# A change to a kernel

A Trainium2 kernel in raw Bass. Each change is traced through the code before it is run; then its result is given, and at the end why.

## The inputs

From the reference program:

~~~python
kernel_name = 'mk_decoder_preln_d2_seqx_r8_c795b5'
~~~

The reference program's inputs, by name, type and shape:

~~~text
x: float32 [4, 256, 256]
ctx_512: float32 [4, 512, 64]
L0_attn_q1_w: float32 [256, 256]
L0_attn_k1_w: float32 [256, 256]
L0_attn_q2_w: float32 [256, 256]
L0_attn_k2_w: float32 [256, 256]
L0_attn_v_w: float32 [256, 256]
L0_attn_o_w: float32 [256, 256]
L0_attn_lambda_param: float32 [16]
L0_xattn_Wq: float32 [2048, 256]
L0_xattn_w_kc_q: float32 [16, 128, 192]
L0_xattn_w_kc_kv: float32 [16, 128, 64]
L0_xattn_W_qr: float32 [16, 192, 64]
L0_xattn_W_kr: float32 [16, 64, 64]
L0_xattn_Wo: float32 [256, 2048]
L0_ffn_gate_weight: float32 [64, 256]
L0_ffn_inv_mapping: int32 [8, 8]
L0_ffn_mask_up_W: float32 [8, 256, 8]
L0_ffn_gate_W: float32 [8, 176, 256]
L0_ffn_gate_qa: float32 [8, 8, 8, 256]
L0_ffn_gate_qb: float32 [8, 8, 176, 8]
L0_ffn_gate_scale: float32 [8, 176]
L0_ffn_up_W: float32 [8, 176, 256]
L0_ffn_up_qa: float32 [8, 8, 8, 256]
L0_ffn_up_qb: float32 [8, 8, 176, 8]
L0_ffn_up_scale: float32 [8, 176]
L0_ffn_down_W: float32 [8, 256, 176]
L0_ffn_down_qa: float32 [8, 8, 8, 176]
L0_ffn_down_qb: float32 [8, 8, 256, 8]
L0_ffn_down_scale: float32 [8, 256]
L0_ffn_sh_gate_W: float32 [352, 256]
L0_ffn_sh_up_W: float32 [352, 256]
L0_ffn_sh_down_W: float32 [256, 352]
L1_attn_W_in: float32 [1024, 256]
L1_attn_conv_w: float32 [512, 1, 4]
L1_attn_conv_b: float32 [512]
L1_attn_W_out: float32 [256, 512]
L1_attn_W_mlp1: float32 [1024, 256]
L1_attn_W_mlp2: float32 [256, 1024]
L1_xattn_Wq: float32 [2048, 256]
L1_xattn_w_kc_q: float32 [16, 128, 192]
L1_xattn_w_kc_kv: float32 [16, 128, 64]
L1_xattn_W_qr: float32 [16, 192, 64]
L1_xattn_W_kr: float32 [16, 64, 64]
L1_xattn_Wo: float32 [256, 2048]
L1_ffn_w_gate: float32 [704, 256]
L1_ffn_w_up: float32 [704, 256]
L1_ffn_w_down: float32 [256, 704]
L1_ffn_up_reorder_index: int32 [256]
L1_ffn_down_reorder_index: int32 [704]
~~~

## The kernel

This version passes the check below. Parts that the changes do not touch are left out, as marked.

~~~python
from contextlib import ExitStack
import concourse.bass as bass
from concourse import mybir
P = 128
NB, S, D = 4, 256, 256
T = NB * S
TB = S // P
NT = T // P
KD = D // P
H = 16
HD = D // H
LC = 512
LT = LC // P
DC, DCQ, R, KH = 64, 192, 64, 128
QH = DCQ // 2
EPS = 1e-5
DI, TAPS, MLP = 512, 4, 1024
XPAD = S + TAPS - 1
FI = 704
FC = (FI + P - 1) // P
FH = FI // 2
# ... lines 22 to 26 left out
NX, NE, MK, MR, MI, TOPK = 64, 8, 8, 8, 176, 6
# ... lines 28 to 37 left out
PLACE = {e: i for i, e in enumerate(ORDER)}
# ... lines 39 to 56 left out
    n = 1
    for d in dims:
        n *= d
    ap = region[base:base + rows, start:start + n // 2].bitcast(dt)
    names = ["a", "b", "c", "d"][:len(dims)]
    if len(dims) > 1:
        ap = ap.rearrange(f"p ({' '.join(names)}) -> p {' '.join(names)}",
                          **dict(zip(names[1:], dims[1:])))
    return ap
def schedule():
    ev = []
    add = lambda *e: ev.append(e)
    n = NB * H
    def folds(layer, c, part):
        if part == 0:
            add("fold_n", layer, c)
        elif part == 1 and layer == 0:
            add("fold_l", c)
        elif part == 2 and layer == 0:
            add("fold_z", c)
        elif part in (1, 2):
            add("fold_y", c, part - 1)
# ... lines 79 to 89 stand in the diff
        if 3 <= i < n + 3:
            add("a_turn", i - 3)
        if i < n:
            add("a_exp", i)
        if 2 <= i <= n + 1:
            add("a_mix", i - 2)
        if 1 <= i <= n:
            add("a_inverse", i - 1)
            add("a_scale", i - 1)
        if i >= 7 and (i - 7) % 4 == 0:
            add("a_heads", (i - 7) // 4)
# ... lines 101 to 109 stand in the diff
                add("a_v", b + 1)
        if i < n and i % 4 < 2 and i // 4 + 1 < n // 4:
            add(("a_q", "a_k")[i % 4], i // 4 + 1)
        if i < NB:
            add("rope", i)
        if i < n and at in FOLDS_AT:
            folds(0, b, FOLDS_AT.index(at))
    forward = {}
    def tokens(b, first):
        steps = [(k, ("f_quant", b, k)) for k in range(3)] + [(3, ("f_xt", b)), (4, ("f_sel", b))]
        for t in range(TB):
            m = TB * b + t
            steps += [(5 + 4 * t + k, e) for k, e in (
                (0, ("f_g", m, 0)), (0, ("f_g", m, 1)), (1, ("f_u", m, 0)), (1, ("f_u", m, 1)), (1, ("f_silu", m)),
                (2, ("f_product", m)), (3, ("f_scale", m)), (4, ("f_rescale", m)), (5, ("f_exponent", m)),
                (6, ("f_sum", m)), (7, ("f_round", m)), (8, ("f_t", m)), (9, ("f_y", m)), (10, ("f_add", m)))]
# ... lines 126 to 132 stand in the diff
            b, g = divmod(p, H // 2)
            if L == 0:
                add("x_q", b, g)
            else:
                add("r_g", b, g, 0)
                if p >= 1:
                    add("r_q", *divmod(p - 1, H // 2))
                add("r_g", b, g, 1)
        ahead = AHEAD[L]
        add("xt", "BE"[L], 0)
# ... lines 143 to 149 stand in the diff
                add("x_scores", L, i)
            if 3 <= i < n + 3:
                add("x_turn", L, i - 3, 0)
                add("x_turn", L, i - 3, 1)
            if i < n:
                add("x_exp", L, i)
            if 1 <= i <= n:
                add("x_norm", L, i - 1)
            if i >= 6 and i % 2 == 0 and i - 6 < n:
                add("x_heads", L, (i - 6) // 2)
            p = i // 2 + ahead
            b, g = divmod(p, H // 2)
            if L == 0 and i % 2 == 1 and p < n // 2:
                add("x_q", b, g)
            if L == 1 and i % 2 == 1 and p <= n // 2:
                if p < n // 2:
                    add("r_g", b, g, 0)
                add("r_q", *divmod(p - 1, H // 2))
            if L == 1 and i % 2 == 0 and ahead < p <= n // 2:
                add("r_g", *divmod(p - 1, H // 2), 1)
            if i >= 21 and (i - 21) % H == 0:
                add("x_out", L, (i - 21) // H, 0)
# ... lines 172 to 177 stand in the diff
                for e in gating((i - 22) // H).get((i - 22) % H, ()):
                    add(*e)
            if L == 1:
# ... lines 181 to 187 stand in the diff
    shared = [("m_sg", 0), ("m_su", 0), ("m_sg", 1), ("m_su", 1), ("m_sy", 0), ("m_sg", 2), ("m_su", 2), ("m_sy", 1),
              ("m_sg", 3), ("m_su", 3), ("m_sy", 2), ("m_sy", 3)]
    after = {1: last[0:1], 2: last[1:2], 3: last[2:4], 5: last[4:5], 6: last[5:7], 9: last[7:8]}
    for k, e in enumerate(shared):
        add(*e)
# ... lines 193 to 203 stand in the diff
    for what, first in ((0, 0), (1, 2), (2, 4), (3, 11)):
        for c in range(FC):
            prepare[first + c // 3].append(("w_fetch", what, c))
    rest = [("w_dmax",), ("w_dall",)] + [("w_quant", 2, p) for p in range(4)]
    for k, e in enumerate(rest):
        prepare[5 + k].append(e)
    for a in range(2):
        rest = [("w_quant", a, p) for p in range(6)] + [("w_turn", a), ("w_gather", a, 0), ("w_gather", a, 1),
                                                        ("w_row", a)]
        for k, e in enumerate(rest):
            prepare[11 + 10 * a + k].append(e)
    for i in range(len(m) + 5):
        if i < len(m):
            if m[i][1] == 0:
                add("m_wx", m[i][0])
            add("m_xe", *m[i])
        if 1 <= i <= len(m):
            add("m_a", *m[i - 1])
        if 2 <= i <= len(m) + 1:
            add("m_g", *m[i - 2])
        if i >= 4 and i % 2 == 0 and i - 4 < len(m):
            add("m_a2", *m[i - 4])
# ... lines 226 to 245 stand in the diff
        else:
            add(*e)
    latent(1)
# ... lines 249 to 255 stand in the diff
    return ev
PE_STEPS = {"xt", "a_q", "a_k", "a_v", "a_scores", "a_turn", "a_heads", "a_out",
            "kv_turn", "fold_n", "fold_l", "fold_z", "fold_y", "fold_u",
            "m_gate", "m_wdt", "m_flat", "m_wt", "m_sg", "m_su", "m_sy", "m_wx", "m_xe", "m_a", "m_g", "m_a2",
            "m_y", "d_x", "d_z", "d_out", "d_m1", "d_m2",
            "w_count", "w_turn", "w_gather", "w_row", "f_xt", "f_sel", "f_g", "f_u", "f_t", "f_y",
            "x_q", "x_scores", "x_turn", "x_heads", "x_out", "r_g", "r_q"}
WIDE, TURN, HEADS, QUERIES, ANY = (0, 2), (2, 2), (4, 1), (5, 1), (6, 4)
RINGS = {n: ring for ring, names in (
    (WIDE, ("a_scores", "x_scores", "fold_y", "w_turn", "w_gather", "w_row")),
    (HEADS, ("a_heads", "x_heads")),
    (QUERIES, ("a_q", "a_k", "x_q", "r_g"))) for n in names}
SLOTS = 10
def area(s):
    if s < 2:
        return s, 0
    if s < 6:
        return s // 2 + 1, 512 * (s % 2)
    return s - 6, 0
def decoder(nc, d, out):
    steps = schedule()
    slot_of, use_of = {}, {}
    used = {ring: 0 for ring in (WIDE, TURN, HEADS, QUERIES, ANY)}
    switch = {}
    last, attention = [{}, {}], True
    for e in steps:
        if e[0] in PE_STEPS:
            if e in (("m_sg", 0), ("xt", "E", 0)):
                attention = e[0] == "xt"
                switch[e] = list(last[attention].values())
            if e[0] == "f_xt" and e[1] == NB - 1:
                attention = False
                switch[e] = list(last[attention].values())
            ring = RINGS.get(e[0], TURN) if attention else ANY
            first, size = ring
            slot_of[e], use_of[e] = first + used[ring] % size, used[ring] // size
# ... lines 292 to 297 stand in the diff
            return ctx.enter_context(nc.sbuf_tensor(name, shape, dt))
        def sem(name):
            return ctx.enter_context(nc.semaphore(name))
        X = sb("X", [P, NT, D])
        XN = sb("XN", [P, NT, D])
        XT = sb("XT", [P, KD, T])
        ident = sb("ident", [P, P])
        work = sb("work", [P, 20 * 1024])
        stats = sb("stats", [P, 2, TB, 6])
        mv = sb("mv", [P, 2, TB, 2])
        rstd = sb("rstd", [P, 2, 2, TB])
        neg_half = sb("neg_half", [P, TB])
        psum = [ctx.enter_context(nc.psum_tensor(f"banks{2 * s}_{2 * s + 1}", [P, 1024], F32)) for s in range(4)]
        def view(e, *dims, rows=P, base=0):
            tensor, start = area(slot_of[e])
            return carve(psum[tensor], start, *dims, rows=rows, base=base)
        def halfwords(e, *dims):
            tensor, start = area(slot_of[e])
            return carve_as(psum[tensor], start, BF16, *dims)
        o = 0
        a_wq = carve(work, o, KD, 4, P); o += 1024
        a_wk = carve(work, o, KD, 4, P); o += 1024
# ... lines 320 to 332 left out
        fold = sb("fold", [P, 10 * 1024])
        Z = carve(fold, 0, KD, H * DC)
        Y = carve(fold, 0, KD, H // 2, 3, P)
        N = carve(fold, KD * H * DCQ, H, 2, DC)
        U = carve(fold, KD * H * DCQ + H * 2 * DC, H // 2, D)
# ... lines 338 to 345 left out
        kv = carve(fold, 2048, NB * LT, DC)
        kv_m = carve(fold, 3072, NB * LT, DC)
        k_cos = carve(fold, 4096, LT, DC)
        k_sin = carve(fold, 4352, LT, DC)
        L = carve(fold, 5632, 4, DC)
        expert = carve(staged[:, :, :].rearrange("p a b -> p (a b)"), 0, EXPERTS, EXPERT)
        m_mu = carve(fold, KD * H * DCQ, NE, P)
        m_WX = carve(fold, 0, 3, T)
        m_sgw = carve(fold, 2048, KD, 3 * P)
        m_suw = carve(fold, 2816, KD, 3 * P)
        m_sdw = carve(fold, 3584, 3, D)
        m_pick = carve(fold, 4352, NE, P)
        m_gw = carve(fold, 5376, KD, NX)
        m_sel = carve(fold, 5504, NX, rows=NX)
# ... lines 360 to 364 left out
        w_Q = carve_as(fold, 8192, BF16, FC, D)
        w_QT = carve_as(fold, 8960, BF16, KD, FI)
        w_urow = carve(fold, 7168, D).bitcast(I32)
        w_iota = carve(fold, 7424, D)
# ... lines 369 to 394 left out
        f_T = [carve(work, at, FI) for at in (16896, 17600, 18304)]
        f_E = [carve(work, at, FI) for at in (19008, 19712, 14848)]
        f_s = sb("f_s", [P, 2, 3, NT])
        d_win = carve(work, 13312, KD, 2 * DI)
        d_wout = carve(work, 15360, DI // P, D)
        d_w1 = carve(work, 16384, KD, MLP)
        d_w2 = carve(work, 18432, MLP // P, D)
        d_conv = sb("d_conv", [P, DI // P, TAPS])
        d_bias = sb("d_bias", [P, DI // P])
        o = 0
        d_N = carve(work, o, 2 * TB, D); o += 1024
        d_XP = carve(work, o, 2, DI // P, XPAD); o += 2 * DI // P * XPAD
        d_C = carve(work, o, 2, DI // P, S)
        d_Z = [carve(side, 1408, DI // P, S), carve(work, 9792, DI // P, S)]
# ... lines 409 to 423 left out
        m_mx = carve(work, o, NT, NE); o += 64
        m_sum = carve(work, o, NT, NE); o += 64
        m_rsum = carve(work, o, NT, NE); o += 64
# ... lines 427 to 436 left out
        m_scal = carve(work, o, NT, NE); o += 64
# ... lines 438 to 450 left out
        dve_step = sem("dve_step")
# ... lines 452 to 458 left out
        norm_rstd = sem("norm_rstd")
        normed = sem("normed")
# ... lines 461 to 469 left out
        d_conv_ready = sem("d_conv_ready")
# ... lines 471 to 494 left out
        expert_loaded = [sem(f"expert_loaded{f}") for f in range(NE)]
# ... lines 496 to 509 left out
        def full(eng, e):
            eng.wait_ge(slot_full[slot_of[e]], use_of[e] + 1)
# ... lines 512 to 515 left out
        def kv_keys(b, half, t):
            return x_KT[DC * half:DC * half + DC, b % 2, :].rearrange("p (c t k) -> p c t k", t=2, k=P)[:, :, t, :]
# ... lines 518 to 520 left out
        def kv_slot(e, half):
            return view(e, LT // 2, P)[DC * half:DC * half + DC]
# ... lines 523 to 530 left out
        def _(sp):
# ... lines 532 to 562 left out
            for f in range(NE):
# ... lines 564 to 574 left out
            sp.dma_start(d_conv[:, :, :], d["d_conv"]).then_inc(d_loaded, 16)
            sp.dma_start(d_bias[:, :], d["d_bias"]).then_inc(d_loaded, 16)
            full(sp, ("m_y", NE - 1, NB - 1))
            for c in range(4):
# ... lines 579 to 581 left out
                if c == 3:
                    full(sp, ("d_out", NB - 1))
# ... lines 584 to 591 left out
        def _(pool):
# ... lines 593 to 596 left out
            def norm(e):
                _, kind, b = e
                n = norm_no[(kind, b)]
                pool.wait_ge(norm_stats, n + 1)
                if kind in "GH":
                    ins = pool.tensor_scalar(rstd[:, n % 2, 0, :], mv[:, n % 2, :, 1], 1e-24, 1.0 / D,
                                             ALU.max, ALU.mult)
                else:
                    ins = pool.tensor_scalar(rstd[:, n % 2, 0, :], mv[:, n % 2, :, 1], EPS, None, ALU.add)
# ... lines 606 to 608 left out
                pool.tensor_tensor(rstd[:, n % 2, 1, :], rstd[:, n % 2, 0, :], neg_half[:, :], ALU.pow)\
                    .then_inc(norm_rstd, 1)
# ... lines 611 to 634 left out
            def w_fetch(e):
# ... lines 636 to 642 left out
                elif what == 1:
# ... lines 644 to 663 left out
                    taken(pool, ("f_u", n, x))
                pool.wait_ge(f_silu, n + 1)
                pool.tensor_tensor(f_T[n % 3], f_T[n % 3], f_SG[:, n % 2, :], ALU.mult).then_inc(f_product, 1)
            def f_sum(e):
                n = e[1]
                pool.wait_ge(f_exponents, n + 1)
                pool.tensor_tensor(f_T[n % 3], f_T[n % 3], f_E[n % 3], ALU.add).then_inc(f_summed, 1)
            def f_add(e):
                n = e[1]
                taken(pool, ("f_y", n))
                pool.tensor_tensor(X[:, n, :], X[:, n, :], f_Y[:, n % 2, :], ALU.add).then_inc(x_done, 1)
            def a_scale(e):
                i = e[1]
                pool.wait_ge(a_inverted, i + 1)
                if i >= 4:
                    full(pool, ("a_turn", i - 4))
                pool.tensor_tensor(a_A[:, i % 4], a_P[:, i % 3, :, 0, :],
                                   by_map(a_r, i)[:, :, 0].unsqueeze(2).to_broadcast([P, 2, S]), ALU.mult)\
                    .then_inc(a_scaled, 1)
            tail = {"rope": rope, "a_scale": a_scale, "w_start": w_start, "w_fetch": w_fetch, "w_dall": w_dall, "f_product": f_product_, "f_sum": f_sum, "f_add": f_add}
            for e in steps:
                if e[0] == "norm":
# ... lines 686 to 692 stand in the diff
                if e[0] == "r_g":
                    r, c = e[2] % 2, rotated(e[3])
                    taken(pool, e)
                    pool.tensor_tensor(r_R[:, r, c], r_R[:, r, c], r_M[:, r, c], ALU.add).then_inc(r_ready, 1)
                if e[0] == "m_gate" and e[1] == 0:
                    for f in range(EXPERTS):
                        scale_expert(f)
                if e[0] == "m_y" and e[2] == NB - 1 and e[1] + EXPERTS < NE:
                    scale_expert(e[1] + EXPERTS)
        @block.scalar
        def _(act):
            act.dma_start(ident[:, :], d["ident"]).then_inc(consts_loaded, 16)
            act.dma_start(qmask[:, :], d["qmask"]).then_inc(consts_loaded, 16)
            act.dma_start(neg_lambda[:, :], d["a_lambda"].partition_broadcast(P)).then_inc(consts_loaded, 16)
            def xt(e):
                b = e[2]
                full(act, e)
                free(act.activation(XT[:, :, b * S:(b + 1) * S], view(e, KD, S), ACT.Copy), e)
            def a_q(e):
                full(act, e)
                if e[1] == 0:
                    act.wait_ge(consts_loaded, 48)
                for m in range(2):
                    ins = act.activation(a_QM[:, e[1] % 2, m, :], view(e, S), ACT.Copy, scale=qmask[:, m:m + 1])
                free(ins, e)
            def a_v(e):
# ... lines 719 to 721 left out
                for t in range(TB):
                    dst = a_V[:, b % 2, t, :].rearrange("p (h c) -> p h c", c=32)[:, :, 0:HD]
                    src = view(e, TB, H, HD)[:, t]
                    ins = act.activation(dst, src, ACT.Copy)
                free(ins, e)
            def a_exp(e):
                i = e[1]
                scores = ("a_scores", i)
# ... lines 730 to 747 left out
            def kv_turn(e):
                _, lay, b = e
                full(act, e)
                for t in range(2):
                    for half in range(2):
                        ins = act.activation(kv_keys(b, half, t), kv_slot(e, t), ACT.Copy)
# ... lines 754 to 772 left out
            def m_gate(e):
# ... lines 774 to 793 left out
            def m_wt(e):
                b = e[1]
                full(act, e)
                for half in range(2):
                    ins = act.activation(m_WT[NX * half:NX * half + NX, b * S:(b + 1) * S], view(e, S, rows=NX),
# ... lines 799 to 815 left out
            def d_x(e):
# ... lines 817 to 821 left out
                if b >= 2:
                    act.wait_ge(d_conv_ready, DI // P * (b - 1))
                free(act.activation(d_XP[:, b % 2, :, TAPS - 1:XPAD], view(e, DI // P, S), ACT.Copy), e)
            def d_z(e):
# ... lines 826 to 829 left out
                free(act.activation(d_Z[b % 2], view(e, DI // P, S), ACT.Silu), e)
            def d_silu(e):
                b = e[1]
                act.wait_ge(d_conv_ready, DI // P * (b + 1))
                for c in range(DI // P):
                    ins = act.activation(d_C[:, b % 2, c, :], d_C[:, b % 2, c, :], ACT.Silu, bias=d_bias[:, c:c + 1])
                ins.then_inc(d_silu_ready, 1)
            def d_m1(e):
                _, b, half = e
                full(act, e)
                free(act.activation(d_M[:, b % 2, 4 * half:4 * half + 4, :], view(e, 4, S), ACT.Relu), e)
# ... lines 841 to 845 left out
            def fold_y(e):
# ... lines 847 to 849 left out
                for h in range(2):
                    src = view(e, 2, 512)[:, h, 0:KD * DCQ].rearrange("p (k q) -> p k q", k=KD)
                    act.activation(Y[:, :, g, 2 * h, :], src[:, :, 0:P], ACT.Copy)
                    for x in range(2):
                        at = 64 * x + 32 * h
                        ins = act.activation(Y[:, :, g, 1, at:at + 32], src[:, :, P + 32 * x:P + 32 * x + 32],
                                             ACT.Copy)
                free(ins, e)
            def w_turn(e):
                full(act, e)
                src = halfwords(e, KD, FC * P)[:, :, 0:FI]
                free(act.activation(w_QT, src, ACT.Copy), e)
            def w_gather(e):
                _, a, k = e
                full(act, e)
                src = view(e, 2, 512)[:, :, 0:FH]
                free(act.activation(w_in[a][:, k, :].rearrange("p (a b) -> p a b", a=2), src, ACT.Copy), e)
            def f_xt(e):
                full(act, e)
                src = halfwords(e, KD, S)
                free(act.activation(f_XT[:, e[1] % 2], src, ACT.Copy), e)
# ... lines 871 to 877 left out
            def f_rescale(e):
                n = e[1]
                act.wait_ge(f_inverse, n + 1)
                act.activation(f_T[n % 3], f_T[n % 3], ACT.Copy, scale=f_s[:, 1, 2, n:n + 1]).then_inc(f_scaled, 1)
            def x_norm(e):
                _, lay, i = e
                if lay == 1:
                    act.wait_ge(x_inverted, i + 1)
                    for a in range(2):
                        ins = act.activation(x_P[:, i % 3, a, :], x_P[:, i % 3, a, :], ACT.Copy,
                                             scale=x_r[:, i % 4, a:a + 1])
                    ins.then_inc(x_norm_ready, 1)
            def f_t(e):
                n = e[1]
                full(act, e)
                src = halfwords(e, FC, P)
                act.activation(f_TT[:, n % 2, 0:FC - 1, :], src[:, 0:FC - 1, :], ACT.Copy)
                free(act.activation(f_TT[0:FI - (FC - 1) * P, n % 2, FC - 1, :],
                                    src[0:FI - (FC - 1) * P, FC - 1, :], ACT.Copy), e)
            todo = {"xt": xt, "a_q": a_q, "a_v": a_v, "a_exp": a_exp, "a_turn": a_turn,
# ... lines 898 to 901 left out
                    "fold_u": copy_to(lambda e: U[:, 2 * e[2]:2 * e[2] + 2, :], 2, D),
                    "m_gate": m_gate, "m_flat": m_flat, "m_su": m_su, "m_wx": m_wx, "m_g": m_g,
                    "d_x": d_x, "d_z": d_z, "d_silu": d_silu, "d_m1": d_m1, "fold_y": fold_y,
                    "w_turn": w_turn, "w_gather": w_gather,
                    "w_row": copy_to(lambda e: w_rows[e[1]], FI),
                    "f_xt": f_xt, "f_sel": copy_to(lambda e: f_XS[:, e[1] % 2], KD, S),
                    "f_silu": f_silu_, "f_rescale": f_rescale, "f_t": f_t, "x_norm": x_norm,
                    "m_wdt": copy_to(lambda e: m_wdT[:, e[1] * S:(e[1] + 1) * S], S, rows=NX),
                    "m_wt": m_wt,
                    "x_exp": x_exp, "x_turn": x_turn}
            for e in steps:
                if e[0] in todo:
                    todo[e[0]](e)
        @block.vector
        def _(dve):
            chain, tap = [0], {}
            def link(ins):
                chain[0] += 1
                ins.then_inc(dve_step, 1)
                dve.wait_ge(dve_step, chain[0])
            def norm(e):
                _, kind, b = e
                n = norm_no[(kind, b)]
                if kind in "GH":
                    for t in range(TB):
                        src = XN[:, TB * b + t, :]
                        ins = dve.scalar_tensor_tensor(out=d_J, in0=src, scalar=1.0, in1=src, op0=ALU.mult,
                                                       op1=ALU.mult, accum_out=mv[:, n % 2, t, 1:2])
                        if t == TB - 1:
# ... lines 931 to 944 stand in the diff
                for t in range(TB):
# ... lines 946 to 952 stand in the diff
                        .then_inc(normed, 1)
            def a_k(e):
                full(dve, e)
                free(dve.tensor_copy(a_KT[:, e[1] % 2, :], view(e, S)), e)
            def a_heads(e):
                full(dve, e)
                free(dve.tensor_copy(a_OT[:, e[1] % 4, :], view(e, S)), e)
            def x_out(e):
                _, lay, b, t = e
                full(dve, e)
                x = X[:, TB * b + t, :]
                free(dve.tensor_tensor(x, view(e, D), x, ALU.add), e)
                taken(dve, e)
            def a_scores(e):
                i = e[1]
                full(dve, e)
                dve.tensor_reduce(a_nm[:, i % 4, :], view(e, 4, S), AX.X, ALU.max, negate=True)\
                    .then_inc(a_max_ready, 1)
            def a_inverse(e):
                i = e[1]
                h = i // 2 * 2 % H
# ... lines 974 to 976 left out
                taken(dve, ("a_scores", i))
# ... lines 978 to 980 left out
            def a_mix(e):
# ... lines 982 to 1015 left out
            def m_gate(e):
# ... lines 1017 to 1024 left out
            def m_top(e):
                _, b, t = e
                ts, n = slice(TB * b, TB * b + TB), TB * b + t
                if t == 0:
                    taken(dve, ("m_gate", b))
# ... lines 1030 to 1042 left out
            def spread(ap, b):
                return per_group(ap, b).unsqueeze(2).to_broadcast([P, TB * NE, MK])
# ... lines 1045 to 1100 left out
                                       ALU.mult), e)
            def m_a2(e):
                full(dve, e)
                for j in range(2):
                    i = PLACE[e[1:]] + j
                    f, b = ORDER[i]
                    rows = slice(64 * j, 64 * j + 64)
                    ins = dve.tensor_tensor(m_H[64:P, i % 4, 1, :], view(e, S)[rows],
                                            m_WX[rows, f % 3, b * S:(b + 1) * S], ALU.mult)
                free(ins, e)
            def m_y(e):
                _, f, b = e
                full(dve, e)
                for t in range(TB):
                    n = TB * b + t
                    ins = dve.scalar_tensor_tensor(out=X[:, n, :], in0=view(e, TB, D)[:, t],
                                                   scalar=m_scal[:, n, f:f + 1], in1=X[:, n, :],
                                                   op0=ALU.mult, op1=ALU.add)
                free(ins, e)
                taken(dve, e)
            def d_x(e):
                b = e[1]
# ... lines 1123 to 1148 stand in the diff
                n = XN[:, TB * b:TB * b + TB, :]
                free(dve.tensor_tensor(n, view(e, TB, D), n, ALU.add), e)
                taken(dve, e)
            def d_m2(e):
                b = e[1]
                xb = X[:, TB * b:TB * b + TB, :]
                link(dve.tensor_tensor(xb, xb, XN[:, TB * b:TB * b + TB, :], ALU.add))
                residual(e)
            def r_g(e):
                _, b, g, a = e
                j = H // 2 * b + g
                full(dve, e)
                if j == 0 and a == 0:
                    dve.wait_ge(r_tables, 32)
                if j >= 2 and a == 0:
                    full(dve, ("r_q", *divmod(j - 2, H // 2)))
                    dve.wait_ge(r_ready, 2 * (j - 1))
                c, q = rotated(a), view(e, 2 - a, S)
                dve.tensor_tensor(r_R[:, j % 2, c, :], q, r_cos[:, 0:2 - a, :], ALU.mult)
                for half in range(2):
                    to, of = slice(64 * half, 64 * half + 64), slice(64 - 64 * half, P - 64 * half)
                    ins = dve.tensor_tensor(r_M[to, j % 2, c, :], q[of], r_sin[to, 0:2 - a, :], ALU.mult)
# ... lines 1171 to 1201 left out
            def w_scaled(a, part):
# ... lines 1203 to 1209 left out
                elif part == 0:
# ... lines 1211 to 1215 left out
                elif part == 1:
# ... lines 1217 to 1225 left out
            def w_quant(e):
# ... lines 1227 to 1231 left out
                elif part == first:
                    exponents(w, w_tmp)
                elif part == first + 1:
# ... lines 1235 to 1238 left out
            def f_quant(e):
                _, b, part = e
                v = f_X[:, b % 2]
                if part == 0:
                    dve.wait_ge(normed, TB * (norm_no[("F", b)] + 1))
                    link(dve.tensor_tensor(v, XN[:, TB * b:TB * b + TB, :],
# ... lines 1245 to 1248 left out
                elif part == 1:
# ... lines 1250 to 1258 left out
            def dequantise(e, a, dst):
                _, n, x = e
                at = slice(x * FH, x * FH + FH)
                full(dve, e)
                free(dve.scalar_tensor_tensor(out=dst[:, at], in0=view(e, FH), scalar=f_s[:, 0, 1, n:n + 1],
                                              in1=w_rows[a][:, at], op0=ALU.mult, op1=ALU.mult), e)
# ... lines 1265 to 1280 left out
            def f_exponent(e):
                n = e[1]
                dve.wait_ge(f_scaled, n + 1)
                link(dve.tensor_scalar(f_E[n % 3].bitcast(I32), f_T[n % 3].bitcast(I32), EXPONENT, None,
                                       ALU.bitwise_and))
                dve.tensor_scalar(f_E[n % 3], f_E[n % 3], FP8_NORMAL, FP8_ROUND, ALU.max, ALU.mult)\
                    .then_inc(f_exponents, 1)
            def f_round(e):
                n = e[1]
                dve.wait_ge(f_summed, n + 1)
                if n >= 2:
                    full(dve, ("f_t", n - 2))
                dve.tensor_tensor(f_TQ[:, n % 2, :], f_T[n % 3], f_E[n % 3], ALU.subtract).then_inc(f_rounded, 1)
            def f_y(e):
                n = e[1]
                full(dve, e)
                if n >= 2:
                    dve.wait_ge(x_done, n - 1)
                free(dve.scalar_tensor_tensor(out=f_Y[:, n % 2, :], in0=view(e, D), scalar=f_s[:, 1, 1, n:n + 1],
                                              in1=w_drow, op0=ALU.mult, op1=ALU.mult), e)
            todo = {"w_count": w_count, "w_dmax": w_dmax, "w_quant": w_quant, "f_quant": f_quant, "f_g": f_g,
                    "f_u": f_u, "f_scale": f_scale, "f_exponent": f_exponent, "f_round": f_round, "f_y": f_y,
# ... lines 1303 to 1309 stand in the diff
                if e[0] in todo:
                    todo[e[0]](e)
        @block.tensor
        def _(pe):
            def group(o, pairs):
                for n, (l, r) in enumerate(pairs):
                    ins = pe.matmul(o, l, r, start=(n == 0), stop=(n == len(pairs) - 1))
                return ins
            def xt(e):
                _, kind, b = e
                if xt_no[(kind, b)] == 0:
                    pe.wait_ge(consts_loaded, 48)
                pe.wait_ge(normed, TB * (norm_no[(kind, b)] + 1))
                o = view(e, KD, TB, P)
# ... lines 1324 to 1330 stand in the diff
                return ins
            def batch(b):
                return XT[:, :, b * S:(b + 1) * S]
            def a_in(w):
                def f(e):
                    b, g = divmod(e[1], 4)
                    if e[1] == 0:
                        pe.wait_ge(*((aq_weights, 16) if e[0] == "a_q" else (a_weights, 48)))
                        taken(pe, ("xt", "A", 0))
                    elif g == 0:
                        taken(pe, ("xt", "A", b))
                    return group(view(e, S), [(w[:, k, g, :], batch(b)[:, k]) for k in range(KD)])
                return f
            def a_v(e):
                b = e[1]
                for t in range(TB):
                    ins = group(view(e, TB, D)[:, t], [(batch(b)[:, k, t * P:(t + 1) * P], a_wv[:, k, :])
                                                       for k in range(KD)])
                return ins
            def a_scores(e):
                i = e[1]
                p, t = divmod(i, 2)
                n = i // 4
                if i % 4 == 0:
                    taken(pe, ("a_q", n))
                    taken(pe, ("a_k", n))
# ... lines 1357 to 1371 left out
            def a_heads(e):
# ... lines 1373 to 1383 left out
            def a_out(e):
                b = e[1]
                for g in range(4):
                    taken(pe, ("a_heads", 4 * b + g))
# ... lines 1388 to 1435 left out
            def x_q(e):
# ... lines 1437 to 1439 left out
                taken(pe, ("xt", "B", b))
# ... lines 1441 to 1480 left out
            def m_gate(e):
                b = e[1]
                taken(pe, ("xt", "C", b))
# ... lines 1484 to 1524 left out
            def part(f, at, *dims, **kw):
                return carve(expert[:, f % EXPERTS, :], at, *dims, **kw)
            def m_wx(e):
# ... lines 1528 to 1531 left out
                for half in range(2):
                    rows = slice(NX * half, NX * half + NX)
                    ins = pe.matmul(view(e, 2, 512)[:, half], m_pick[rows, f, :],
                                    m_WT[rows, 512 * half:512 * half + 512], start=True, stop=True)
# ... lines 1536 to 1564 left out
            def m_a2(e):
# ... lines 1566 to 1568 left out
                for c, n in enumerate((P, ML)):
                    for j, (f, b) in enumerate(pair):
# ... lines 1571 to 1583 left out
            def wide_in(w, at):
                def f(e):
                    b = e[1]
                    c0 = at(e)
# ... lines 1588 to 1592 left out
            def d_x(e):
                taken(pe, ("xt", "G", e[1]))
                pe.wait_ge(d_loaded, 96)
                return wide_in(d_win, lambda e: 0)(e)
            def d_out(e):
                b = e[1]
                pe.wait_ge(d_gated, b + 1)
                for t in range(TB):
                    ins = group(view(e, TB, D)[:, t], [(d_C[:, b % 2, c, t * P:(t + 1) * P], d_wout[:, c, :])
                                                       for c in range(DI // P)])
                return ins
            def d_m1(e):
                taken(pe, ("xt", "H", e[1]))
                return wide_in(d_w1, lambda e: 4 * e[2])(e)
            def d_m2(e):
                b = e[1]
                taken(pe, ("d_m1", b, 1))
# ... lines 1610 to 1623 left out
            def r_g(e):
# ... lines 1625 to 1627 left out
                taken(pe, ("xt", "E", b))
# ... lines 1629 to 1707 left out
            todo = {"w_count": w_count, "w_turn": w_turn, "w_gather": w_gather, "w_row": w_row, "f_xt": f_xt,
                    "f_sel": f_sel, "f_g": hidden, "f_u": hidden, "f_t": f_t, "f_y": f_y,
                    "d_x": d_x, "d_z": wide_in(d_win, lambda e: 4), "d_out": d_out, "d_m1": d_m1, "d_m2": d_m2,
                    "fold_y": fold_y, "r_g": r_g, "r_q": r_q,
                    "m_gate": m_gate, "m_wdt": m_wdt, "m_flat": m_flat, "m_wt": m_wt, "m_sg": shared_in(m_sgw),
                    "m_su": shared_in(m_suw), "m_sy": m_sy, "m_wx": m_wx, "m_xe": m_xe, "m_a": m_a, "m_g": m_g, "m_a2": m_a2,
                    "m_y": m_y,
                    "xt": xt, "a_q": a_in(a_wq), "a_k": a_in(a_wk), "a_v": a_v, "a_scores": a_scores, "a_turn": a_turn,
                    "a_heads": a_heads, "a_out": a_out, "kv_turn": kv_turn, "fold_n": fold_n, "fold_l": fold_l,
                    "fold_z": fold_z, "fold_u": fold_u, "x_q": x_q, "x_scores": x_scores, "x_turn": x_turn,
                    "x_heads": x_heads, "x_out": x_out}
            for e in steps:
# ... lines 1720 to 1726 left out
def host_layout(i):
# ... lines 1728 to 1758 left out
    rest = [np.r_[64:QH], np.r_[QH + 64:DCQ]]
    both = np.concatenate([rest[0], rest[0], rest[1], rest[1]])
    a["r_cos"], a["r_sin"] = (np.stack([w.T[main], w.T[both]], axis=1) for w in (cos, sin))
    chunks = np.zeros((8, P, CHUNK), np.float32)
    for lay in range(2):
# ... lines 1764 to 1770 left out
        else:
            kc = w["w_kc_q"].transpose(1, 0, 2)[:, :, np.concatenate([main] + rest)]
            wide = np.zeros((R, H, 2, 2, 2, 32), np.float32)
            for h in range(H):
                wide[:, h, 0] = qr[:, h, main].reshape(R, 2, 2, 32)
                for x in range(2):
                    wide[:, h, 1, x, h % 2] = qr[:, h, rest[x]]
            qr = wide
        for c in range(4):
            h = slice(4 * c, 4 * c + 4)
            for at, v in ((CQR, qr), (CKR, kr), (CKC, kc), (CWQ, wq), (CKV, kvw), (CWO, wo)):
                part = v[:, h].reshape(v.shape[0], -1)
                chunks[4 * lay + c, :part.shape[0], at:at + part.shape[1]] = part
    a["chunks"] = chunks
    a["d_win"] = rows(f("L1_attn_W_in").T, KD)
    a["d_wout"] = rows(f("L1_attn_W_out").T, DI // P)
    a["d_w1"] = rows(f("L1_attn_W_mlp1").T, KD)
    a["d_w2"] = rows(f("L1_attn_W_mlp2").T, MLP // P)
    a["d_conv"] = rows(f("L1_attn_conv_w").reshape(DI, TAPS), DI // P)
    a["d_bias"] = f("L1_attn_conv_b").reshape(DI // P, P).T
# ... lines 1791 to 1806 left out
    mu = np.zeros((KD, NX, NE, P), np.float32)
    pick = np.zeros((2, NX, NE, P), np.float32)
    for e in range(NE):
        mu[:, MK * e:MK * (e + 1), e, :] = q["mask_up_W"][e].T.reshape(MK, KD, P).transpose(1, 0, 2)
        for k in range(MK):
            for half in (0, 64):
                pick[:, MK * e + k, e, half + MR * k:half + MR * (k + 1)] = 1.0
    mu, pick = mu.reshape(P, NE, P), pick.reshape(P, NE, P)
    a["m_mu"], a["m_pick"] = mu, pick
    ex = np.zeros((NE, P, EXPERT), np.float32)
    for e in range(NE):
# ... lines 1818 to 1853 left out
def kernel(**inputs):
# ... lines 1855 to 1859 left out
    for name, a in host_layout(inputs).items():
        arrays[f"in_{name}"] = a
        aps[name] = nc.dram_tensor(f"in_{name}", a.shape, mybir.dt.from_np(a.dtype), kind="ExternalInput").ap()
    out = nc.dram_tensor("out_x", (NB, S, D), F32, kind="ExternalOutput").ap()
# ... lines 1864 to 1866 left out
~~~

## The check

Each version is built for the chip and then run in the instruction-level simulator with its race detector on. The run must end, and the outputs must be finite and agree with the reference within bounds. A version can fail by a data race, a semaphore race, a deadlock, NaN or inf, wrong values, a read of memory that it has not written, or a refusal by the build. The simulator fills memory that was never written with NaN and refuses most reads of bytes that still belong to an earlier tile.

## Change 1, to the kernel above

~~~diff
--- before.py
+++ after.py
@@ -79,11 +79,12 @@
         elif part == 3:
             add("fold_u", layer, c)
     add("norm", "A", 0)
+    add("scale", "A", 0)
     add("xt", "A", 0)
     add("a_q", 0)
     add("a_k", 0)
     add("a_v", 0)
-    for i in range(n + 5):
+    for i in range(n + 6):
         b, at = divmod(i, H)
         if i < n:
             add("a_scores", i)
@@ -101,9 +102,13 @@
         if i >= 20 and (i - 20) % H == 0:
             add("a_out", (i - 20) // H)
             add("norm", "B", (i - 20) // H)
+        if i >= 21 and (i - 21) % H == 0:
+            add("scale", "B", (i - 21) // H)
         if b + 1 < NB:
             if at == 2:
                 add("norm", "A", b + 1)
+            elif at == 3:
+                add("scale", "A", b + 1)
             elif at == 5:
                 add("xt", "A", b + 1)
             elif at == 10:
@@ -126,7 +131,7 @@
         for k, e in steps:
             forward.setdefault(first + k, []).append(e)
     for b in range(NB - 1):
-        tokens(b, H * b + 23)
+        tokens(b, H * b + 24)
     def latent(L):
         nxt = "CF"[L]
         def queries(p):
@@ -143,7 +148,7 @@
         add("kv_turn", L, 0)
         for p in range(ahead):
             queries(p)
-        for i in range(n + 7):
+        for i in range(n + 8):
             if i % H == 4 and i // H + 1 < NB:
                 add("xt", "BE"[L], i // H + 1)
             if i < n:
@@ -172,6 +177,8 @@
             if i >= 22 and (i - 22) % H == 0:
                 add("x_out", L, (i - 22) // H, 1)
                 add("norm", nxt, (i - 22) // H)
+            if i >= 23 and (i - 23) % H == 0:
+                add("scale", nxt, (i - 23) // H)
             if i < n and i % H == H // 2 and i // H + 1 < NB:
                 add("kv_turn", L, i // H + 1)
             if L == 0 and i >= 23 and (i - 22) // H < NB - 1:
@@ -181,7 +188,7 @@
                 for e in forward.pop(i, ()):
                     add(*e)
     def gating(b):
-        return {1: [("xt", "C", b)], 2: [("m_gate", b)], 3: [("m_top", b, 0)], 4: [("m_top", b, 1)],
+        return {2: [("xt", "C", b), ("m_gate", b)], 3: [("m_top", b, 0)], 4: [("m_top", b, 1)],
                 5: [("m_wdt", b)], 6: [("m_flat", b)], 7: [("m_soft", b)], 8: [("m_wt", b)]}
     latent(0)
     last = [e for es in gating(NB - 1).values() for e in es]
@@ -193,11 +200,17 @@
         for g in after.get(k, ()):
             add(*g)
     m = ORDER
-    inner = {31: [("norm", "G", 0)], 32: [("xt", "G", 0), ("d_x", 0)],
-             33: [("d_z", 0), ("norm", "G", 1), ("d_conv", 0, 0)],
-             34: [("xt", "G", 1), ("d_x", 1), ("d_conv", 0, 1)],
-             35: [("d_z", 1), ("d_silu", 0), ("norm", "G", 2), ("d_conv", 1, 0)],
-             36: [("xt", "G", 2), ("d_x", 2), ("d_out", 0), ("norm", "H", 0), ("d_conv", 1, 1), ("d_silu", 1)]}
+    both = lambda kind, b: [("norm", kind, b), ("scale", kind, b)]
+    inner = {30: both("D", 0) + both("G", 0), 31: [("xt", "G", 0), ("d_x", 0)],
+             32: [("d_conv", 0, 0), ("d_z", 0), ("norm", "D", 1), ("d_conv", 0, 1), ("scale", "D", 1),
+                  ("norm", "G", 1), ("d_conv", 0, 2), ("scale", "G", 1)],
+             33: [("xt", "G", 1), ("d_x", 1), ("d_conv", 0, 3), ("d_silu", 0)],
+             34: [("d_conv", 1, 0), ("d_z", 1), ("norm", "D", 2), ("d_conv", 1, 1), ("scale", "D", 2),
+                  ("norm", "G", 2), ("d_conv", 1, 2), ("scale", "G", 2), ("d_gate", 0)],
+             35: [("d_out", 0), ("xt", "G", 2), ("d_x", 2), ("norm", "H", 0), ("d_conv", 1, 3), ("scale", "H", 0),
+                  ("d_silu", 1)],
+             36: [("d_z", 2), ("norm", "D", 3), ("d_conv", 2, 0), ("scale", "D", 3), ("norm", "G", 3),
+                  ("d_conv", 2, 1), ("scale", "G", 3), ("d_gate", 1)]}
     prepare = {i: [] for i in range(len(m) + 5)}
     prepare[0].append(("w_start",))
     prepare[1].append(("w_count",))
@@ -226,20 +239,21 @@
         if i >= 5:
             f, b = m[i - 5]
             add("m_y", f, b)
-            if f == NE - 1:
-                add("norm", "D", b)
         for e in prepare[i] + inner.get(i, []):
             add(*e)
-    rest = [("d_z", 2), ("norm", "G", 3), ("d_conv", 2, 0), ("d_out", 1), ("xt", "G", 3), ("norm", "H", 1), ("d_conv", 2, 1),
-            ("d_silu", 2), ("xt", "H", 0), ("d_m1", 0, 0), ("d_m1", 0, 1), ("fold", 0, 0), ("fold", 0, 1),
-            ("d_x", 3), ("d_conv", 3, 0), ("fold", 0, 2), ("fold", 0, 3),
-            ("d_m2", 0), ("norm", "E", 0), ("d_z", 3), ("d_conv", 3, 1), ("d_silu", 3), ("fold", 1, 0), ("fold", 1, 1),
-            ("xt", "H", 1), ("d_m1", 1, 0), ("d_m1", 1, 1), ("d_out", 2), ("norm", "H", 2),
-            ("fold", 1, 2), ("fold", 1, 3), ("d_m2", 1), ("norm", "E", 1), ("fold", 2, 0), ("fold", 2, 1),
-            ("xt", "H", 2), ("d_m1", 2, 0), ("d_m1", 2, 1), ("d_out", 3), ("norm", "H", 3),
-            ("fold", 2, 2), ("fold", 2, 3), ("d_m2", 2), ("norm", "E", 2), ("fold", 3, 0), ("fold", 3, 1),
-            ("xt", "H", 3), ("d_m1", 3, 0), ("d_m1", 3, 1), ("fold", 3, 2), ("fold", 3, 3),
-            ("d_m2", 3), ("norm", "E", 3)]
+    rest = [("xt", "H", 0), ("d_m1", 0, 0), ("d_m1", 0, 1),
+            ("d_out", 1), ("norm", "H", 1), ("d_conv", 2, 2), ("scale", "H", 1), ("d_conv", 2, 3), ("d_silu", 2),
+            ("xt", "G", 3), ("d_x", 3), ("d_m2", 0), ("norm", "E", 0), ("d_conv", 3, 0), ("scale", "E", 0),
+            ("d_z", 3), ("d_conv", 3, 1), ("d_gate", 2), ("d_conv", 3, 2),
+            ("xt", "H", 1), ("d_m1", 1, 0), ("d_conv", 3, 3), ("d_silu", 3), ("d_m1", 1, 1),
+            ("d_out", 2), ("norm", "H", 2), ("scale", "H", 2), ("fold", 0, 0), ("fold", 0, 1), ("d_gate", 3),
+            ("d_m2", 1), ("norm", "E", 1), ("scale", "E", 1), ("xt", "H", 2), ("d_m1", 2, 0), ("d_m1", 2, 1),
+            ("d_out", 3), ("norm", "H", 3), ("scale", "H", 3), ("fold", 0, 2), ("fold", 0, 3),
+            ("d_m2", 2), ("norm", "E", 2), ("scale", "E", 2), ("fold", 1, 0), ("fold", 1, 1),
+            ("xt", "H", 3), ("d_m1", 3, 0), ("d_m1", 3, 1), ("fold", 1, 2), ("fold", 1, 3),
+            ("d_m2", 3), ("norm", "E", 3), ("scale", "E", 3),
+            ("fold", 2, 0), ("fold", 2, 1), ("fold", 2, 2), ("fold", 2, 3),
+            ("fold", 3, 0), ("fold", 3, 1), ("fold", 3, 2), ("fold", 3, 3)]
     for e in rest:
         if e[0] == "fold":
             folds(1, *e[1:])
@@ -249,7 +263,7 @@
     tokens(NB - 1, 0)
     late = {}
     for i, es in forward.items():
-        late.setdefault(i - (n + 7) if i >= n + 7 else i, []).extend(es)
+        late.setdefault(i - (n + 8) if i >= n + 8 else i, []).extend(es)
     for i in sorted(late):
         for e in late[i]:
             add(*e)
@@ -292,6 +306,8 @@
             used[ring] += 1
             last[not attention][slot_of[e]] = e
     norm_no = {e[1:]: n for n, e in enumerate(e for e in steps if e[0] == "norm")}
+    gh = [e[1:] for e in steps if e[0] == "norm" and e[1] in "GH"]
+    gh_no = {e: n for n, e in enumerate(gh)}
     xt_no = {e[1:]: n for n, e in enumerate(e for e in steps if e[0] == "xt")}
     with ExitStack() as ctx:
         def sb(name, shape, dt=F32):
@@ -686,7 +702,7 @@
                     norm(e)
                 if e[0] in tail:
                     tail[e[0]](e)
-                if e[0] == "d_silu":
+                if e[0] == "d_gate":
                     b = e[1]
                     pool.wait_ge(d_silu_ready, b + 1)
                     pool.tensor_tensor(d_C[:, b % 2], d_C[:, b % 2], d_Z[b % 2], ALU.mult).then_inc(d_gated, 1)
@@ -931,14 +947,6 @@
                             ins.then_inc(norm_stats, 1)
                         else:
                             link(ins)
-                    dve.wait_ge(norm_rstd, n + 1)
-                    if b >= 2:
-                        full(dve, ("xt", kind, b - 2))
-                    elif kind == "H":
-                        full(dve, ("xt", "G", b + 2))
-                    for t in range(TB):
-                        dve.tensor_scalar(d_N[:, TB * (b % 2) + t, :], XN[:, TB * b + t, :],
-                                          rstd[:, n % 2, 1, t:t + 1], None, ALU.mult).then_inc(normed, 1)
                     return
                 if kind == "A":
                     dve.wait_ge(x_loaded[b], 16)
@@ -946,7 +954,18 @@
                     link(dve.bn_stats(stats[:, n % 2, t, :], X[:, TB * b + t, :]))
                     dve.bn_aggr(mv[:, n % 2, t, :], stats[:, n % 2, t, :]).then_inc(norm_stats, 1) \
                         if t == TB - 1 else link(dve.bn_aggr(mv[:, n % 2, t, :], stats[:, n % 2, t, :]))
+            def scale(e):
+                _, kind, b = e
+                n = norm_no[(kind, b)]
                 dve.wait_ge(norm_rstd, n + 1)
+                if kind in "GH":
+                    g = gh_no[(kind, b)]
+                    if g >= 2:
+                        full(dve, ("xt", *gh[g - 2]))
+                    for t in range(TB):
+                        dve.tensor_scalar(d_N[:, TB * (g % 2) + t, :], XN[:, TB * b + t, :],
+                                          rstd[:, n % 2, 1, t:t + 1], None, ALU.mult).then_inc(normed, 1)
+                    return
                 for t in range(TB):
                     dve.tensor_scalar(XN[:, TB * b + t, :], X[:, TB * b + t, :], mv[:, n % 2, t, 0:1],
                                       rstd[:, n % 2, 1, t:t + 1], ALU.subtract, ALU.mult)\
@@ -1123,26 +1142,25 @@
                 if b == 0:
                     dve.memset(d_XP[:, :, :, 0:TAPS - 1].rearrange("p a b c -> p (a b) c"), 0.0).then_inc(m_pads, 1)
             def d_conv_(e):
-                _, b, half = e
-                if half == 0:
+                _, b, j = e
+                if j == 0:
                     taken(dve, ("d_x", b))
                     if b >= 2:
                         full(dve, ("d_out", b - 2))
-                for j in (0, 1) if half == 0 else (2, 3):
-                    for c in range(DI // P):
-                        x, w = d_XP[:, b % 2, c, j:j + S], d_conv[:, c, j:j + 1]
-                        if j == 0:
-                            ins = dve.tensor_scalar(d_C[:, b % 2, c, :], x, w, None, ALU.mult)
-                        else:
-                            dve.wait_ge(dve_step, tap[b, j - 1, c])
-                            ins = dve.scalar_tensor_tensor(out=d_C[:, b % 2, c, :], in0=x, scalar=w,
-                                                           in1=d_C[:, b % 2, c, :], op0=ALU.mult, op1=ALU.add)
-                        if j == TAPS - 1:
-                            ins.then_inc(d_conv_ready, 1)
-                        else:
-                            chain[0] += 1
-                            tap[b, j, c] = chain[0]
-                            ins.then_inc(dve_step, 1)
+                for c in range(DI // P):
+                    x, w = d_XP[:, b % 2, c, j:j + S], d_conv[:, c, j:j + 1]
+                    if j == 0:
+                        ins = dve.tensor_scalar(d_C[:, b % 2, c, :], x, w, None, ALU.mult)
+                    else:
+                        dve.wait_ge(dve_step, tap[b, j - 1, c])
+                        ins = dve.scalar_tensor_tensor(out=d_C[:, b % 2, c, :], in0=x, scalar=w,
+                                                       in1=d_C[:, b % 2, c, :], op0=ALU.mult, op1=ALU.add)
+                    if j == TAPS - 1:
+                        ins.then_inc(d_conv_ready, 1)
+                    else:
+                        chain[0] += 1
+                        tap[b, j, c] = chain[0]
+                        ins.then_inc(dve_step, 1)
             def d_out(e):
                 b = e[1]
                 full(dve, e)
@@ -1303,7 +1321,7 @@
                     "d_x": d_x, "d_conv": d_conv_, "d_out": d_out, "d_m2": d_m2, "r_g": r_g,
                     "m_gate": m_gate, "m_top": m_top, "m_flat": m_flat_, "m_soft": m_soft, "m_su": m_su, "m_xe": m_xe, "m_a": m_a, "m_g": m_g,
                     "m_a2": m_a2, "m_y": m_y, "m_sy": residual,
-                    "norm": norm, "a_k": a_k, "a_heads": a_heads, "a_scores": a_scores, "a_inverse": a_inverse, "a_mix": a_mix,
+                    "norm": norm, "scale": scale, "a_k": a_k, "a_heads": a_heads, "a_scores": a_scores, "a_inverse": a_inverse, "a_mix": a_mix,
                     "a_out": residual,
                     "x_scores": x_scores, "x_norm": x_norm, "x_heads": x_heads, "x_out": x_out}
             for e in steps:
@@ -1324,7 +1342,7 @@
                 for t in range(TB):
                     for k in range(KD):
                         if kind in "GH":
-                            src = d_N[:, TB * (b % 2) + t, k * P:(k + 1) * P]
+                            src = d_N[:, TB * (gh_no[kind, b] % 2) + t, k * P:(k + 1) * P]
                         else:
                             src = XN[:, TB * b + t, k * P:(k + 1) * P]
                         ins = pe.transpose(o[:, k, t, :], src, ident[:, :])
~~~

### Trace

1. Hunks in order.
- A: `("scale", kind, b)` steps are added for A and B, and the loop runs to n+6.
- B: `tokens` starts at H*b+24.
- C: the `latent` loop runs to n+8, with `("scale", nxt, b)` at i=23+16b.
- D: `gating` moves xt C to key 2.
- E: `inner` is rewritten with D and G norms, scales, single-tap d_conv and d_gate.
- F: the automatic norm D is removed and `rest` is rewritten.
- G: `late` folds at n+8.
- H: `gh`, `gh_no` are added.
- I: Pool's gate product moves from d_silu to d_gate.
- J: DVE `norm` is split into `norm` (stats, mv, norm_stats) and `scale` (rstd, XN or d_N, normed).
- K: d_conv takes one tap per step.
- L: PE's xt reads d_N slot `gh_no % 2`.

2. Loop ends, n=64. First loop: i=68 gives norm B 3, and i=69 gives (69-21)=48, so scale B 3; range(70) includes it. For b=0, the norm is at 20 and the scale at 21. A norms sit at at=2, scales at 3, xt A at 5. In `latent`, norm 3 is at 70 and scale 3 at 71, the last trip of range(72). B's norm and scale (at=4,5) do not interleave with A's (2,3), so `normed` counts TB*(norm_no+1) in norm order.

3. Gating: xt C b now falls at i=24+16b, after scale C b at 23+16b. `last` holds the same eight events in the same order, because the dict order gives xt C then m_gate. The slices in `after` still fit.

4. Tokens: f_quant b is at 16b+24, after scale F b at 16b+23. The last key of b=2 is 56+19=75, and 75-72=3; formerly 74-71=3. Relative timing at the seam is the same. f_quant 3 comes after scale F 3 at 71.

5. Is mv/rstd parity safe? Each scale n must precede norm n+2 on DVE. In `inner`: D0,s,G0,s; D1,s,G1,s; D2,s,G2,s; H0,s; D3,s,G3,s; `rest` alternates in the same way. No norm starts before the previous scale is issued.

6. Placement of D norms: the ORDER lines are left out, so m_y(7,b) cannot be located directly. The old `inner` had norm G 0, 1, 2 at 31, 33, 35, which is consistent with m_y(7,b) at 30, 32, 34, 36, though that is not proved. At i, m_y comes before inner, so the new D placement fits such an order.

7. d_N slots. gh = G0,G1,G2,H0,G3,H1,H2,H3. Scale G2 (g=2) waits `full(dve, ("xt", *gh[g - 2]))`, which is xt G0 at 31. H0 waits xt G1 at 33. G3 (at 36) waits xt G2 at 35. H1 waits xt H0, first in rest. H2 waits xt G3, and H3 waits xt H1. Each stands earlier in step order, and PE reads `gh_no[kind, b] % 2`, the slot that was written. No cycle and no overwrite.

8. Convolution and gate. conv(0,0) at 32 follows d_x 0 at 31. d_silu 0 at 33 needs d_conv_ready 4, from conv(0,3) at 33, which is listed before it. d_x 2 at 35 needs 4; d_x 3 needs 8, from conv(1,3) at 35. conv(2,0) at 36 needs d_out 0 at 35; conv(3,0) needs d_out 1, earlier in rest. d_z b precedes d_silu b on ACT for all four b, so d_silu_ready also covers d_Z. d_gate 0 (34) precedes d_out 0 (35), gate 1 (36) precedes d_out 1, and gates 2 and 3 precede theirs. The tap waits name earlier chain values, and links by norms in between only raise `chain`. No deadlock here.

9. Now the neighbours on DVE of each new scale. inner[30] expands to norm D 0, scale D 0, norm G 0, scale G 0. Scale D 0 issues two instructions: t=0 writes XN[:, 0, :] with `.then_inc(normed, 1)`, and t=1 writes XN[:, 1, :] the same way. Nothing waits afterwards. Norm G 0 then begins with `src = XN[:, TB * b + t, :]` and the scalar_tensor_tensor reading XN[:, 0, :]. What orders this read after the write?

10. The `norm` body for G/H is fully printed: no wait stands before its first instruction. `link(ins)` waits only after it. The last DVE wait before the read is `norm_rstd`, n+1, at the head of scale D 0, issued before the write. So XN tile 0 is written and read on DVE with no semaphore between them, only the t=1 scale. For t=1 the link after t=0's reading waits on a later DVE instruction, so that read is covered.

11. Does queue order suffice? The Trainium skill's VectorE page says the DRAIN does not make a same-engine read-after-write safe; on silicon one intervening op removed the stale read, but this is a measurement and not a semaphore. The passing code orders such pairs explicitly: f_quant waits `normed` for XN written by DVE itself, d_out ends with `taken(dve, e)` before norm H, and each tap waits `tap[b, j - 1, c]` although three ops lie between. An edge made by one intervening op is therefore not what this kernel relies on.

12. Was it ordered before? Formerly norm D 0 came at the m_y step and norm G 0 one iteration later. Waits of the intervening m_ steps lay between, among them `taken(dve, e)` at the end of m_y, which waits for a slot released by a later DVE instruction. That separation could supply the order. Now pairs D1/G1, D2/G2 and D3/G3 are adjacent as well: `("scale", "D", 1), ("norm", "G", 1)`; `("scale", "D", 2), ("norm", "G", 2)`; `("scale", "D", 3), ("norm", "G", 3)`. The d_conv steps stand between norm and scale, not between scale D and norm G.

13. Remaining places. Early writes to d_N, d_XP and d_C in `work` may meet MoE buffers whose offsets are left out; no finding. Norm H after d_out has its `taken`. Norm E after d_m2 follows `residual`, whose body is left out.

14. Weighing: the counts, slots and step orders close. The unordered read of XN tile 0 by norm G right after scale D occurs on every schedule, first at i=30. The values would probably still come out right, so the forecast is that the race detector reports it. The doubt is whether the detector accepts in-order execution across one intervening instruction.

Verdict before the run: it fails with a data race (chance of passing: 30 in 100).

### Result

The version failed with a data race.

~~~text
RaceCondition: Single-core race (core 0)
READ(XN) without proper synchronization with prior op WRITE(XN) which is DVE instruction #1067, but this READ is only synchronized with DVE instructions through #1066.
Prior Instruction I-5426 : DVE TensorScalarPtr wait:S[norm_rstd]>=13 out=[dt.float32@XN_set:[[2048, 128], [1, 256]]] in=[dt.float32@X_set:[[2048, 128], [1, 256]], dt.float32@mv_set:[[8, 128], [1, 1]], dt.float32@rstd_set+2:[[8, 128], [1, 1]]] op0=AluOpType.subtract reverse0=False op1=AluOpType.mult reverse1=False apply_transpose=False is_tensor_scalar_addr=False is_scalar_tensor_tensor=False is_tensor_tensor_scan=False negate_second_output=False  update:S[normed]++1
Current Instruction I-5428 : DVE TensorScalarPtr out=[dt.float32@work_set+12928:[[20480, 128], [1, 256]], dt.float32@mv_set+5:[[8, 128], [1, 1]]] in=[dt.float32@XN_set:[[2048, 128], [1, 256]], 1, dt.float32@XN_set:[[2048, 128], [1, 256]]] op0=AluOpType.mult reverse0=False op1=AluOpType.mult reverse1=False apply_transpose=False is_tensor_scalar_addr=False is_scalar_tensor_tensor=True is_tensor_tensor_scan=False negate_second_output=False  update:S[dve_step]++1
~~~

## Trying a fix

Steps 9 and 10 found it. The message's WRITE(XN), DVE #1067, is scale D 0's t=0 write; the READ is norm G 0's first instruction, synchronized only through #1066. Its `normed` increment is never awaited there. G 1 to 3 have the same gap; H follows `taken(dve, e)`.

~~~diff
--- before.py
+++ after.py
@@ -940,4 +940,6 @@
                 n = norm_no[(kind, b)]
                 if kind in "GH":
+                    if kind == "G":
+                        dve.wait_ge(normed, TB * (norm_no[("D", b)] + 1))
                     for t in range(TB):
                         src = XN[:, TB * b + t, :]
~~~

The wait counts both XN writes of scale D b. Scales follow norm order and all stand in the DVE queue, so the count is reached exactly and without a deadlock, as in `f_quant`. No space is added. The remaining risk is a second fault that the first hid: the earlier writes to `d_N`, `d_XP` and `d_C` may meet expert buffers at left-out offsets, and `m_y` placement is unprinted. Chance of passing: 77 in 100.

The patched version passed the check.

The run confirms that the added wait ends the reported race and that no second fault shows in the check; the patched version was not run on a chip. The patch cures the fault at all four G norms. The wait covers both tiles of scale D, while the reported read is of the first tile only. The printed code shows no other place to mend.

## Why change 1 failed

The message decides the rule: on DVE a same-engine read needs a wait or an explicit drain that covers the write. The VectorE page of the Trainium skill says that the DRAIN does not make a same-engine read-after-write safe. In the passing kernel, waits of the steps between the D norm and norm G likely ordered the pair, but ORDER is left out.

On a chip, one DVE instruction (the t=1 scale) lies between, and the same page measured that one intervening DVE op removed the stale read. Stale data is therefore unlikely, though that is a measurement and no guarantee.

The trace in hindsight. The forecast was right, and steps 9 and 10 decided it. Steps 6 and 12 rested on the left-out ORDER lines for where norm D stood and what protected it. Step 10's view that the t=1 read is covered by the link was not tested alone: the patched version waits for both tiles anyway. The result settles the doubt of step 14: one intervening DVE instruction does not satisfy the checker. Step 13 left early writes into `work` open; the patched version has the same placements and no race was reported there, which settles nothing about the chip.

To carry over. When a schedule change brings a DVE producer and a DVE consumer of one buffer next to each other, look for a wait between them that cannot pass before the producer has completed. It may be on the semaphore that the producer increments, on one that a later instruction of the same engine increments, or on one raised by work that itself waited for the producer. The old distance may have held the only such waits.
